# A change to a kernel

A Trainium2 kernel in raw Bass. Each change is traced through the code before it is run; then its result is given, and at the end why.

## The inputs

From the reference program:

~~~python
kernel_name = 'mk_adj_preln_d1_adj_r2_1c3452'
~~~

The reference program's inputs, by name, type and shape:

~~~text
x: float32 [2048, 256]
adj: int32 [2048, 2048]
nodemask: int32 [2048]
L0_gnn_h_target: float32 [2048, 256]
L0_gnn_ln1_scale: float32 [256]
L0_gnn_ln1_bias: float32 [256]
L0_gnn_Wq: float32 [256, 256]
L0_gnn_bq: float32 [256]
L0_gnn_Wk: float32 [256, 256]
L0_gnn_bk: float32 [256]
L0_gnn_Wv: float32 [256, 256]
L0_gnn_bv: float32 [256]
L0_gnn_Wo: float32 [256, 256]
L0_gnn_bo: float32 [256]
L0_gnn_ln2_scale: float32 [256]
L0_gnn_ln2_bias: float32 [256]
L0_gnn_W1: float32 [256, 1024]
L0_gnn_W2: float32 [1024, 256]
~~~

## The kernel

This version passes the check below. Parts that the changes do not touch are left out, as marked.

~~~python
from contextlib import ExitStack
import concourse.bass as bass
from concourse import mybir
F32 = mybir.dt.float32
BF16 = mybir.dt.bfloat16
I32 = mybir.dt.int32
U32 = mybir.dt.uint32
ACT = mybir.ActivationFunctionType
ALU = mybir.AluOpType
AX_X = mybir.AxisListType.X
P = 128
HEADS = 8
# ... lines 13 to 17 left out
CHUNK = 512
# ... lines 19 to 31 left out
def graph_attention(nc, x, adj, nodemask, h_target, ln1_scale, ln1_bias, Wq, bq, Wk, bk, Wv, bv, Wo, bo,
                    ln2_scale, ln2_bias, W1, W2, out):
    S, D = x.shape
    FF = W1.shape[1]
    NCH = S // CHUNK
    ST = S // P
    NP = ST // 2
    DC = D // P
# ... lines 40 to 51 left out
    kv_saved = nc.dram_tensor("kv_saved", [S, 2 * D], F32).ap()
    kv_rows = kv_saved.rearrange("(n p) d -> p n d", p=P)
    with ExitStack() as ctx:
        def sb(name, shape, dt, scope=ctx):
            return scope.enter_context(nc.sbuf_tensor(name, shape, dt))
        def sem(name):
            return ctx.enter_context(nc.semaphore(name))
        def psum(name):
            return ctx.enter_context(nc.psum_tensor(name, [P, 2, CHUNK], F32))
        wide, lines, small, turned = psum("wide"), psum("lines"), psum("small"), psum("turned")
        query_ps, far_query = lines[:, 0, 0:D], lines[:, 0, D:2 * D]
        acc = lines[:, 1, 0:WIDE]
        weights = small[:, 1, 0:PLACES * HEADS]
        words = small[:, 0, 0:2 * P].rearrange("p (t w) -> p t w", w=P)
        shifted = small[:, 1, 0:D]
        moved_ps = small[:, 1, 352:352 + 2 * (REST + 2)].rearrange("p (t r) -> p t r", r=REST + 2)
        offsets_ps = small[:, 1, 384:388].rearrange("p (k t) -> p k t", t=2)
        context_ps, attended_ps = turned[:, 0, 0:D], turned[:, 0, D:2 * D]
        VECTORS = (ln1_scale, ln1_bias, bo, ln2_scale, ln2_bias, bv)
        NV = DC * len(VECTORS) + ST
        ident = sb("ident", [P, P], F32)
        powers = sb("powers", [P, ST, P], BF16)
        before = sb("before", [P, P], F32)
# ... lines 75 to 95 left out
        newton = sb("newton", [P, TILES, 1], F32)
        rstd = sb("rstd", [P, ST, 1], F32)
        shift_t = sb("shift_t", [P, ST, 1], F32)
        rstd_t = sb("rstd_t", [P, ST, 1], F32)
        stats_y = sb("stats_y", [P, 2, 6], F32)
        moments_y = sb("moments_y", [P, 2, 2, 2], F32)
        rstd_y = sb("rstd_y", [P, 2, 2, 1], F32)
        minus_half = sb("minus_half", [P, TILES], F32)
        shift_y = sb("shift_y", [P, 2, 2, 1], F32)
        bk_row = sb("bk_row", [P, D], F32)
        bq_row = sb("bq_row", [P, D], F32)
        wq = sb("wq", [P, DC, D], F32)
# ... lines 108 to 114 stand in the diff
        sorted_keys = sb("sorted_keys", [P, ST, KEYS + 3], F32)
        index = sb("index", [P, ST, KEYS], I32)
        bound = sb("bound", [P, ST, PLACES], F32)
        far_valid_t = sb("far_valid_t", [P, 2, REST], F32)
        over = sb("over", [P, ST], F32)
        moved = sb("moved", [P, 2, REST + 2], F32)
        far_rank = sb("far_rank", [P, 2], F32)
        picked = sb("picked", [P, 2, REST], F32)
        far_key = sb("far_key", [P, ST], F32)
        far_index = sb("far_index", [P, ST], I32)
        counted = sb("counted", [P, ST], F32)
        bad = sb("bad", [P, 3 * ST + 4], F32)
# ... lines 127 to 130 left out
        adjacency = sb("adjacency", [P, TILES, S], BF16, main)
# ... lines 132 to 136 left out
        owner_from = sb("owner_from", [P, 2, P], F32, main)
        owner_T = sb("owner_T", [P, 2, 2, P], F32, main)
        with ExitStack() as late:
            near = sb("near", [P, RING, PLACES, 2 * D], F32, late)
            logits = sb("logits", [P, PLACES, HEADS], F32, late)
            values = sb("values", [P, PLACES, WIDE], F32, late)
            context = sb("context", [P, D], F32, late)
            context_T = sb("context_T", [P, DC, P], F32, late)
            y = sb("y", [P, TILES, D], F32, late)
            xr = sb("xr", [P, 2, 2, D], F32, late)
            with ExitStack() as last:
                yT = sb("yT", [P, 2, DC, 2 * P], F32, last)
# ... lines 149 to 155 stand in the diff
            wkv = sb("wkv", [P, DC, 2 * D], F32, early)
            kv_out = sb("kv_out", [P, 2, TILES, 2 * D], F32, early)
        main.close()
        with ExitStack() as slow:
            slow_logits = sb("slow_logits", [P, 2, S // 2], F32, slow)
            slow_turn = sb("slow_turn", [P, ST, P], F32, slow)
            slow_k = sb("slow_k", [P, ST, D], F32, slow)
            slow_kT = sb("slow_kT", [P, GROUPS, S], F32, slow)
# ... lines 164 to 170 stand in the diff
            slow_context = sb("slow_context", [P, GROUPS, P], F32, slow)
            slow_x = sb("slow_x", [P, D], F32, slow)
            slow_y = sb("slow_y", [P, D], F32, slow)
            slow_yT = sb("slow_yT", [P, DC, P], F32, slow)
            slow_hidden = sb("slow_hidden", [P, FC, P], F32, slow)
            slow_result = sb("slow_result", [P, D], F32, slow)
            slow_gamma = sb("slow_gamma", [P, D], F32, slow)
            slow_beta = sb("slow_beta", [P, D], F32, slow)
        x_in = [sem(f"x_in{c}") for c in range(NCH)]
        x_in_half = [sem(f"x_in_half{h}") for h in range(HALF)]
        ht_in = [sem(f"ht_in{c}") for c in range(NCH)]
        wkv_in = sem("wkv_in")
# ... lines 183 to 211 left out
        t_affine = sem("t_affine")
# ... lines 213 to 223 left out
        indexed = sem("indexed")
        bounded = sem("bounded")
        shared = sem("shared")
        offset_made = sem("offset_made")
        moved_made = sem("moved_made")
        near_in = [sem(f"near_in{i}") for i in range(RING)]
        far_in = [sem(f"far_in{i}") for i in range(RING)]
        query_in = sem("query_in")
        far_query_in = sem("far_query_in")
        scored = sem("scored")
        exped = sem("exped")
        weighed = sem("weighed")
# ... lines 236 to 242 stand in the diff
        measured = sem("measured")
        rooted_y = sem("rooted_y")
        normed_y = sem("normed_y")
        y_turned = sem("y_turned")
        y_affine = sem("y_affine")
        widened = sem("widened")
        gelu_out = sem("gelu_out")
        narrowed = sem("narrowed")
        x_again = [sem("x_again_even"), sem("x_again_odd")]
        finished = sem("finished")
        stored = [sem("stored_even"), sem("stored_odd")]
# ... lines 254 to 259 left out
        slow_q_in = sem("slow_q_in")
# ... lines 261 to 275 left out
        slow_mixed = sem("slow_mixed")
# ... lines 277 to 283 left out
        gate = {n: sem(f"gate_{n}") for n in ("sp", "pool", "act", "dve", "pe")}
# ... lines 285 to 291 left out
        def pair_of(e):
            return slice(2 * e, 2 * e + 2)
        def row_vector(v):
            return v.rearrange("(o d) -> o d", o=1).to_broadcast([P, D])
        def query_bank(e):
            return e % 2 if e < NP - 2 else 1
# ... lines 298 to 316 left out
        def pair_in(n, first):
            e = (n - first) // 2
            return e if (n - first) % 2 == 0 and 0 <= e < NP else None
        def levelled_in(n):
            return pair_in(n, -4)
        def ranked_in(n):
            return pair_in(n, -3)
        def owned_in(n):
            return pair_in(n, -2)
        def shared_in(n):
            return pair_in(n, -1)
        def normed_in(n):
            return pair_in(n, 2)
        def widened_in(n):
            return pair_in(n, 3)
        def narrowed_in(n):
# ... lines 333 to 338 stand in the diff
        def _(sp):
            for h in range(HALF):
                sp.dma_start(xs[:, half_of(h), :], x_rows[:, half_of(h), :]).then_inc(x_in_half[h], 16)
            sp.dma_start(xs[:, rows_of(1), :], x_rows[:, rows_of(1), :]).then_inc(x_in[1], 16)
            sp.dma_start(wkv[:, :, 0:D], Wk.rearrange("(c p) n -> p c n", p=P)).then_inc(wkv_in, 16)
            sp.dma_start(wkv[:, :, D:2 * D], Wv.rearrange("(c p) n -> p c n", p=P)).then_inc(wkv_in, 16)
            sp.dma_start(xs[:, rows_of(2), :], x_rows[:, rows_of(2), :]).then_inc(x_in[2], 16)
            sp.dma_start(bk_row[:], row_vector(bk)).then_inc(rows_in, 16)
            sp.dma_start(xs[:, rows_of(3), :], x_rows[:, rows_of(3), :]).then_inc(x_in[3], 16)
            sp.dma_start(bq_row[:], row_vector(bq)).then_inc(rows_in, 16)
            sp.dma_start(wo[:], Wo.rearrange("(c p) n -> p c n", p=P)).then_inc(wo_in, 16)
            sp.dma_start(ht[:, rows_of(0), :], ht_rows[:, rows_of(0), :]).then_inc(ht_in[0], 16)
            sp.dma_start(wq[:], Wq.rearrange("(c p) n -> p c n", p=P)).then_inc(wq_in, 16)
            for c in range(1, NCH):
                sp.dma_start(ht[:, rows_of(c), :], ht_rows[:, rows_of(c), :]).then_inc(ht_in[c], 16)
            for c in range(NCH - 1):
# ... lines 355 to 357 left out
            final = NCH - 1
# ... lines 359 to 367 left out
            for e in range(2):
                sp.dma_start(xr[:, e], x_rows[:, pair_of(e), :]).then_inc(x_again[e], 16)
            for e in range(NP):
                sp.wait_ge(finished, 2 * (e + 1))
                sp.dma_start(out_rows[:, pair_of(e), :], result[:, e % 2]).then_inc(stored[e % 2], 16)
                if e + 2 < NP:
                    sp.dma_start(xr[:, e % 2], x_rows[:, pair_of(e + 2), :]).then_inc(x_again[e % 2], 16)
            general = load_flag(sp, "sp")
            for parity in range(2):
                sp.wait_ge(stored[parity], 16 * NP // 2)
            with sp.If(general):
                sp.dma_start(slow_k[:], kv_rows[:, :, 0:D]).then_inc(slow_loaded, 16)
                sp.dma_start(slow_v[:], kv_rows[:, :, D:2 * D]).then_inc(slow_loaded, 16)
                sp.dma_start(slow_gamma[:], row_vector(ln2_scale)).then_inc(slow_loaded, 16)
                sp.dma_start(slow_beta[:], row_vector(ln2_bias)).then_inc(slow_loaded, 16)
                sp.sem_inc(slow_stored, 16)
                with sp.Fori(0, ST) as j:
                    sp.wait_ge(slow_scored, j * HEADS + 1)
                    sp.sem_inc(gate["sp"], 1)
                    sp.wait_ge(slow_summed, j + 1)
# ... lines 388 to 394 stand in the diff
                    sp.sem_inc(gate["sp"], 1)
                    sp.dma_start(out_rows[:, bass.ds(j, 1), :].rearrange("p o d -> p (o d)"), slow_result[:]
                                 ).then_inc(slow_stored, 16)
                sp.wait_ge(slow_stored, 16 * (ST + 1))
        @block.gpsimd
        def _(pool):
            def load_adj(m):
                if m >= TILES:
                    pool.wait_ge(worded, m // 2 - 1)
                pool.dma_start(adjacency[:, m % TILES, :], adj_rows[m]).then_inc(adj_in[m % TILES], 16)
            def roots_of(ts, signal, done, variance, mean, root, centre):
                nc.gpsimd.tensor_tensor(root[:, ts, :], variance, minus_half[:, 0:ts.stop - ts.start, None], ALU.pow
# ... lines 407 to 419 left out
            def root_target(c):
                ts, done = rows_of(c), ROOTS_T * c
                pool.wait_ge(norm_t, TARGET_STEPS * (c + 1))
                nc.gpsimd.tensor_scalar(rstd_t[:, ts, :], second_t[:, ts, 1:2], EPS, None, ALU.add).then_inc(rooted_t, 1)
                pool.wait_ge(rooted_t, done + 1)
                roots_of(ts, rooted_t, done + 1, rstd_t[:, ts, :], second_t[:, ts, 0:1], rstd_t, shift_t)
            def root_pair(e):
# ... lines 427 to 429 left out
                nc.gpsimd.tensor_scalar(rstd_y[:, e % 2], moments_y[:, e % 2, :, 1:2], EPS, None, ALU.add
# ... lines 431 to 440 left out
            nc.gpsimd.memset(ident[:], 0.0).then_inc(made, 1)
            pool.dma_start(vec_rows[NV - ST:NV, :], nodemask.rearrange("(n p) -> n p", p=P)).then_inc(nodes_in, 16)
            pool.wait_ge(made, 1)
            nc.gpsimd.affine_select(out=ident[:], in_=ident[:], compare_op=ALU.not_equal, fill=1.0, base=0,
                                    pattern=[[-1, P]], channel_multiplier=1).then_inc(made, 1)
            nc.gpsimd.memset(minus_half[:], -0.5).then_inc(made, 1)
            nc.gpsimd.memset(powers[:], 0.0).then_inc(made, 1)
# ... lines 448 to 466 left out
            for b in range(ST):
                nc.gpsimd.affine_select(out=powers[:, b, :], in_=powers[:, b, :], compare_op=ALU.not_equal,
# ... lines 469 to 478 left out
            def gather(n, slots):
                for s in slots:
# ... lines 481 to 485 left out
                    pool.indirect_dma_start(
                        out=near[:, n % RING, s, :], out_offset=None, in_=kv_saved,
                        in_offset=bass.IndirectOffsetOnAxis(ap=ids.bitcast(U32), axis=0),
                        bounds_check=S - 1, oob_is_err=False
# ... lines 490 to 513 left out
            with pool.If(general):
                pool.wait_ge(slow_loaded, 16 * 4)
                with pool.Fori(0, ST) as j:
                    pool.wait_ge(slow_masked, j * (PAIRS * HEADS) + 1)
                    pool.sem_inc(gate["pool"], 1)
                    pool.dma_start(slow_adj[:].rearrange("p a s -> p (a s)"),
                                   adj_rows[bass.ds(j, 1)].rearrange("o p s -> (o p) s")).then_inc(slow_adj_in, 16)
        @block.scalar
        def _(act):
# ... lines 523 to 545 left out
            def normalise_target(c):
                act.wait_ge(rooted_t, ROOTS_T * (c + 1))
                for t in range(c * TILES, (c + 1) * TILES):
                    nc.scalar.activation(ht[:, t, :], ht[:, t, :], ACT.Identity, bias=shift_t[:, t, :],
                                         scale=rstd_t[:, t, :]).then_inc(normed_t, 1)
            def source_affine(c):
# ... lines 552 to 556 left out
                for d in range(DC):
                    nc.scalar.activation(hsT[:, c % 2, d, :], wide[:, d, :], ACT.Identity, bias=beta1[:, d:d + 1],
# ... lines 559 to 561 left out
                    c, t = n // TILES, n % TILES
                    if n == 0:
                        act.wait_ge(nodes_made, 1)
                    if c >= 2 and t == 0:
                        act.wait_ge(kv_stored[c % 2], 16)
                    act.wait_ge(kv_projected, n + 1)
                    nc.scalar.activation(kv_out[:, c % 2, t, D:2 * D], turned[:, n % 2, 0:D], ACT.Copy,
                                         scale=nodes[:, n:n + 1]).then_inc(v_out, 1)
            def target_affine(c):
                act.wait_ge(t_turned, c + 1)
                if c == 0:
                    act.wait_ge(rest_made, 2)
# ... lines 574 to 579 stand in the diff
                act.wait_ge(adj_in[m % TILES], 16 * (m // TILES + 1))
                nc.scalar.activation(adjacency[:, m % TILES, :], adjacency[:, m % TILES, :], ACT.Square,
                                     accum_out=squares[:, m:m + 1]).then_inc(squared, 1)
            def place_query(n):
                act.wait_ge(q_out, n // 2 + 1)
                if n:
                    act.wait_ge(scored, SCORE_STEPS * (n - 1) + 2)
                else:
                    act.wait_ge(k_out, ST)
                nc.scalar.copy(query_ps, q_rows[:, n, :]).then_inc(query_in, 1)
            act.wait_ge(made, 2)
            load_exp(0)
# ... lines 592 to 623 left out
            nc.scalar.mul(wq[:], wq[:], QSCALE).then_inc(q_scaled, 1)
            values_out(11)
            square(2)
            values_out(12)
            square(3)
            values_out(13, 14, 15)
            target_affine(0)
            normalise_target(2)
            target_affine(1)
            place_query(0)
            normalise_target(3)
            target_affine(2)
# ... lines 636 to 641 stand in the diff
                    act.wait_ge(weighed, n)
                nc.scalar.activation(weights, logits[:].rearrange("p s h -> p (s h)"), ACT.Exp).then_inc(exped, 1)
            def weights_to_sum(n):
                if n:
                    act.wait_ge(summed_up, n)
                nc.scalar.activation(values[:, :, D:WIDE], logits[:], ACT.Exp).then_inc(exped, 1)
            def divide(n):
                act.wait_ge(inverted, n + 1)
                if n:
                    act.wait_ge(context_turned, n)
                for h in range(HEADS):
                    hs = slice(h * HD, (h + 1) * HD)
                    nc.scalar.activation(context[:, hs], acc[:, hs], ACT.Copy, scale=sums_inverse[:, n, h:h + 1]
# ... lines 655 to 667 left out
                                         bias=beta2_col[:, d:d + 1], scale=gamma2_col[:, d:d + 1]
                                         ).then_inc(y_affine, 1)
            def gelu(e, parts):
                for f in parts:
                    act.wait_ge(widened, FC // 2 * e + f + 1)
                    if e and f == 0:
                        act.wait_ge(narrowed, 2 * e)
                    nc.scalar.activation(hidden[:, 2 * f:2 * f + 2, :],
                                         wide[:, f % 2, :].rearrange("p (f t) -> p f t", f=2), ACT.Gelu_apprx_tanh
                                         ).then_inc(gelu_out, 1)
            def copy_context(n):
                act.wait_ge(context_turned, n + 1)
# ... lines 680 to 685 stand in the diff
                    act.wait_ge(y_turned, n // 2 - 1)
                nc.scalar.copy(y[:, n % TILES, :], attended_ps).then_inc(y_copied, 1)
            for n in range(0, ROUNDS, 2):
                e = narrowed_in(n)
                if 0 < n <= ST:
                    divide(n - 1)
                if n + 1 < ST:
                    place_query(n + 1)
                if e is not None:
# ... lines 695 to 700 stand in the diff
                        load_exp(n)
                if n < ST:
                    exponentials(n)
                if n and n + FIRST_SQUARES < ST:
                    square(n + FIRST_SQUARES)
                if 0 < n <= ST:
# ... lines 707 to 712 stand in the diff
                m = n + 1
                e = widened_in(m)
                if m + 1 < ST:
                    place_query(m + 1)
                if e is not None:
                    affine_pair(e)
                if m <= ST:
                    divide(m - 1)
                if m < ST:
# ... lines 722 to 729 stand in the diff
                    copy_y(m - 1)
                if m + FIRST_SQUARES < ST:
                    square(m + FIRST_SQUARES)
            general = load_flag(act, "act")
            with act.If(general):
                act.wait_ge(slow_loaded, 16 * 4)
                for g in range(GROUPS):
                    for half in range(2):
                        act.wait_ge(slow_k_turned, 2 * g + half + 1)
                        nc.scalar.copy(slow_kT[:, g, half * (S // 2):(half + 1) * (S // 2)],
                                       (wide if half == 0 else lines)[:].rearrange("p a t -> p (a t)")
                                       ).then_inc(slow_k_out, 1)
# ... lines 742 to 744 left out
                with act.Fori(0, ST) as j:
                    act.wait_ge(slow_q_turned, j + 1)
                    act.sem_inc(gate["act"], 1)
                    nc.scalar.copy(slow_qT[:].rearrange("p g t -> p (g t)"), small[:, 0, 0:D]).then_inc(slow_q_out, 1)
                    for h in range(HEADS):
# ... lines 750 to 752 left out
                        for b in range(2):
                            nc.scalar.copy(slow_turn[:, b * (ST // 2):(b + 1) * (ST // 2), :],
                                           (wide, lines)[b][:].rearrange("p a (i t) -> p (a i) t", t=P)
                                           ).then_inc(slow_copied, 1)
                        if h % PER == PER - 1:
                            act.wait_ge(slow_done, j * HEADS + h + 1)
                            nc.scalar.copy(slow_context[:, h // PER, :], turned[:, 0, 0:P]).then_inc(slow_out, 1)
                    act.wait_ge(slow_y_turned, j + 1)
                    nc.scalar.copy(slow_yT[:].rearrange("p d t -> p (d t)"), small[:, 1, 0:DC * P]
                                   ).then_inc(slow_y_out, 1)
                    act.wait_ge(slow_widened, j + 1)
                    for b in range(2):
                        nc.scalar.activation(slow_hidden[:, b * (FC // 2):(b + 1) * (FC // 2), :],
                                             wide[:, b, :].rearrange("p (f t) -> p f t", t=P),
                                             ACT.Gelu_apprx_tanh).then_inc(slow_gelu, 1)
        @block.vector
        def _(dve):
# ... lines 770 to 786 left out
            def norm_rows(ts, base, tiles):
                dve.wait_ge(rectified, ts.stop)
                row_stats(xs, ts.start, second, ts.start, norm_h, base, tiles)
                nc.vector.tensor_scalar(spread[:, ts, :], moments[:, ts, 1:2], EPS, EPS * EPS, ALU.mult, ALU.add
                                        ).then_inc(norm_h, 1)
                dve.wait_ge(norm_h, base + 2 * tiles + 1)
                nc.vector.tensor_tensor(spread[:, ts, :], spread[:, ts, :], second[:, ts, 1:2], ALU.add
# ... lines 794 to 798 left out
            def norm_target(c):
                dve.wait_ge(ht_in[c], 16)
                row_stats(ht, c * TILES, second_t, c * TILES, norm_t, TARGET_STEPS * c)
            def keys_out(c, ts):
# ... lines 803 to 806 left out
                for t in ts:
                    n = c * TILES + t
                    dve.wait_ge(kv_projected, n + 1)
                    nc.vector.scalar_tensor_tensor(out=kv_out[:, c % 2, t, 0:D], in0=lines[:, n % 2, 0:D],
                                                   scalar=nodes[:, n:n + 1], in1=bk_row[:], op0=ALU.mult, op1=ALU.add
                                                   ).then_inc(k_out, 1)
            def queries_out(e):
# ... lines 814 to 816 left out
                nc.vector.tensor_tensor(q_rows[:, pair_of(e), :],
                                        turned[:, query_bank(e), :].rearrange("p (t d) -> p t d", t=2),
                                        bq_row[:, None, :].to_broadcast([P, 2, D]), ALU.add).then_inc(q_out, 1)
            def make_rest():
                dve.wait_ge(rest_projected, 1)
                nc.vector.tensor_tensor(added_col[:], bo_col, small[:, 1, 0:DC], ALU.add).then_inc(rest_made, 1)
                dve.wait_ge(rest_made, 1)
                nc.vector.tensor_tensor(rest_col[:], added_col[:], beta1, ALU.add).then_inc(rest_made, 1)
# ... lines 825 to 828 left out
            def make_counts():
# ... lines 830 to 835 left out
                nc.vector.tensor_scalar(count1[:], count0[:], 1.0, None, ALU.add).then_inc(counts_made, 1)
# ... lines 837 to 873 left out
            def make_index(e):
                ts = pair_of(e)
                nc.vector.tensor_scalar(index[:, ts, :], sorted_keys[:, ts, 0:KEYS].bitcast(I32), 16, None,
                                        ALU.logical_shift_right).then_inc(indexed, 1)
                nc.vector.tensor_scalar(bound[:, ts, 0:SLOTS], sorted_keys[:, ts, 0:SLOTS], BIG, -BIG / 2, ALU.mult, ALU.add
# ... lines 879 to 881 left out
                nc.vector.tensor_scalar(index[:, ts, :], index[:, ts, :], -FIRST_KEY, 0 if first else None, ALU.add,
                                        *([ALU.max] if first else [])).then_inc(indexed, 1)
            def share_a(e):
                ts, done = pair_of(e), SHARE_STEPS * e
# ... lines 886 to 888 left out
                nc.vector.tensor_reduce(over[:, ts], far_valid_t[:], AX_X, ALU.add).then_inc(shared, 1)
            def take_offsets(e):
                dve.wait_ge(offset_made, e + 1)
                nc.vector.tensor_copy(sorted_keys[:, pair_of(e), OFF:END + 1:2], offsets_ps.rearrange("p k t -> p t k")
# ... lines 893 to 907 left out
            def take_shared(e):
                ts, done = pair_of(e), SHARE_STEPS * e
# ... lines 910 to 912 left out
                nc.vector.tensor_scalar(far_rank[:], moved[:, :, REST], -1.0, lane[:, 0:1], ALU.mult, ALU.add
# ... lines 914 to 924 left out
                nc.vector.tensor_scalar(far_index[:, ts], far_index[:, ts], -FIRST_KEY, 0 if first else None, ALU.add,
                                        *([ALU.max] if first else [])).then_inc(shared, 1)
                nc.vector.tensor_scalar(bound[:, ts, SLOTS], far_key[:, ts], BIG, -BIG / 2, ALU.mult, ALU.add
# ... lines 928 to 940 left out
            nc.vector.tensor_copy(columns[:], small[:, 1, 0:NV]).then_inc(columns_made, 1)
# ... lines 942 to 998 left out
            def sum_scores(n):
# ... lines 1000 to 1003 left out
                nc.vector.tensor_reduce(logits[:],
                                        near[:, n % RING, :, 0:D].rearrange("p s (h i) -> p s h i", i=HD), AX_X, ALU.add
# ... lines 1006 to 1032 left out
            def finish(e):
# ... lines 1034 to 1036 left out
                for t in range(2):
                    n = 2 * e + t
                    dve.wait_ge(narrowed, 2 * e + 2)
                    nc.vector.scalar_tensor_tensor(out=result[:, e % 2, t, :], in0=turned[:, 1, t * D:(t + 1) * D],
                                                   scalar=nodes[:, n:n + 1], in1=xr[:, e % 2, t, :], op0=ALU.mult,
                                                   op1=ALU.add).then_inc(finished, 1)
            def test_ranges():
# ... lines 1044 to 1053 left out
                nc.vector.tensor_reduce(counted[:], every, AX_X, ALU.add).then_inc(tested, 1)
# ... lines 1055 to 1063 left out
            def make_flag():
                dve.wait_ge(bad_turned, 1)
                nc.vector.tensor_reduce(bad_one[:], small[0:1, 1, 0:P], AX_X, ALU.max).then_inc(tested, 1)
# ... lines 1067 to 1116 left out
            with dve.If(general):
# ... lines 1118 to 1120 left out
                with dve.Fori(0, ST) as j:
# ... lines 1122 to 1127 left out
                    for h in range(HEADS):
# ... lines 1129 to 1131 left out
                        for b in range(2):
                            nc.vector.scalar_tensor_tensor(out=slow_logits[:, b], in0=slow_adj[:, b], scalar=MASKED,
                                                           in1=(wide, lines)[b][:].rearrange("p a t -> p (a t)"),
                                                           op0=ALU.mult, op1=ALU.add).then_inc(slow_masked, 1)
                        dve.wait_ge(slow_masked, j * (PAIRS * HEADS) + 2 * h + 3)
                        nc.vector.tensor_reduce(slow_max[:, 0:1], row, AX_X, ALU.max).then_inc(slow_maxed, 1)
                        dve.wait_ge(slow_maxed, j * (2 * HEADS) + 2 * h + 1)
                        nc.vector.tensor_scalar(slow_max[:, 1:2], slow_max[:, 0:1], -1.0, None, ALU.mult
                                                ).then_inc(slow_maxed, 1)
                        dve.wait_ge(slow_exped, n + 1)
                        nc.vector.tensor_reduce(slow_sum[:, 0:1], row, AX_X, ALU.add).then_inc(slow_scaled, 1)
                        dve.wait_ge(slow_scaled, j * (3 * HEADS) + 3 * h + 1)
                        nc.vector.reciprocal(slow_sum[:, 1:2], slow_sum[:, 0:1]).then_inc(slow_scaled, 1)
                        dve.wait_ge(slow_scaled, j * (3 * HEADS) + 3 * h + 2)
                        nc.vector.tensor_scalar(slow_logits[:], slow_logits[:], slow_sum[:, 1:2], None, ALU.mult
                                                ).then_inc(slow_scaled, 1)
                    dve.wait_ge(slow_x_in, j * 16 + 16)
                    dve.sem_inc(gate["dve"], 1)
# ... lines 1150 to 1156 stand in the diff
                    dve.sem_inc(gate["dve"], 1)
                    nc.vector.bn_aggr(second[:, 0, :], stats[:, 0, :]).then_inc(slow_mixed, 1)
                    dve.wait_ge(slow_mixed, base + 3)
                    nc.vector.tensor_scalar(sv, second[:, 0, 1:2], EPS, None, ALU.add).then_inc(slow_mixed, 1)
                    dve.wait_ge(slow_mixed, base + 4)
                    nc.vector.tensor_scalar(sr.bitcast(I32), sv.bitcast(I32), 1, None, ALU.arith_shift_right
                                           ).then_inc(slow_mixed, 1)
                    dve.wait_ge(slow_mixed, base + 5)
                    nc.vector.tensor_scalar(sr.bitcast(I32), sr.bitcast(I32), -1, RSQRT_GUESS, ALU.mult, ALU.add
                                           ).then_inc(slow_mixed, 1)
                    dve.wait_ge(slow_mixed, base + 6)
                    for k in range(NEWTON):
                        nc.vector.tensor_tensor(sn, sr, sr, ALU.mult).then_inc(slow_mixed, 1)
                        dve.wait_ge(slow_mixed, base + 7 + 3 * k)
                        nc.vector.scalar_tensor_tensor(out=sn, in0=sv, scalar=-0.5, in1=sn, op0=ALU.mult, op1=ALU.mult
                                                      ).then_inc(slow_mixed, 1)
                        dve.wait_ge(slow_mixed, base + 8 + 3 * k)
                        nc.vector.scalar_tensor_tensor(out=sr, in0=sn, scalar=1.5, in1=sr, op0=ALU.add, op1=ALU.mult
                                                      ).then_inc(slow_mixed, 1)
                        dve.wait_ge(slow_mixed, base + 9 + 3 * k)
                    nc.vector.tensor_scalar(y_, y_, second[:, 0, 0:1], sr, ALU.subtract, ALU.mult
                                           ).then_inc(slow_mixed, 1)
                    dve.wait_ge(slow_mixed, base + 7 + 3 * NEWTON)
                    nc.vector.tensor_tensor(y_, y_, slow_gamma[:], ALU.mult).then_inc(slow_mixed, 1)
                    dve.wait_ge(slow_mixed, base + 8 + 3 * NEWTON)
                    nc.vector.tensor_tensor(y_, y_, slow_beta[:], ALU.add).then_inc(slow_mixed, 1)
                    dve.wait_ge(slow_mixed, base + 9 + 3 * NEWTON)
                    nc.vector.tensor_scalar(y_, y_, nodes[:, bass.ds(j, 1)], None, ALU.mult).then_inc(slow_mixed, 1)
                    dve.wait_ge(slow_mixed, base + 10 + 3 * NEWTON)
                    dve.wait_ge(slow_stored, j * 16 + 16)
                    dve.sem_inc(gate["dve"], 1)
                    nc.vector.tensor_tensor(slow_result[:], y_, slow_x[:], ALU.add).then_inc(slow_mixed, 1)
                    dve.wait_ge(slow_mixed, base + 11 + 3 * NEWTON)
                    dve.wait_ge(slow_narrowed, j + 1)
                    nc.vector.tensor_tensor(slow_result[:], lines[:, 0, 0:D], slow_result[:], ALU.add
                                            ).then_inc(slow_summed, 1)
        @block.tensor
        def _(pe):
            def turn(dst, src, t0, signal, ready):
                for t in range(TILES):
                    pe.wait_ge(ready, t0 + t + 1)
                    for d in range(DC):
                        mm = pe.transpose(dst[:, d, t * P:(t + 1) * P], src[:, t0 + t, d * P:(d + 1) * P], ident[:])
                mm.then_inc(signal, 1)
            def turn_source(c):
                if c:
                    pe.wait_ge(x_affine, DC * c)
                turn(wide, xs, c * TILES, x_turned, normed_h)
            def turn_target(c):
                if c == 0:
                    pe.wait_ge(x_affine, DC * NCH)
                else:
                    pe.wait_ge(t_affine, DC * c)
                turn(wide, ht, c * TILES, t_turned, normed_t)
# ... lines 1211 to 1225 left out
            def query_pair(e):
                c = e // 2
                pe.wait_ge(q_scaled, 2)
                pe.wait_ge(t_affine, DC * (c + 1))
                if e < 2:
                    pe.wait_ge(k_out, ST)
                    pe.wait_ge(v_out, ST)
                else:
                    pe.wait_ge(q_out, e if query_bank(e - 1) == query_bank(e) else e - 1)
                for t in range(2):
                    n = 2 * e + t
                    for d in range(DC):
# ... lines 1238 to 1243 stand in the diff
                for d in range(DC):
                    mm = pe.matmul(shifted, added_col[:, d:d + 1].to_broadcast([P, P]), wq[:, d, :],
                                   start=(d == 0), stop=(d == DC - 1))
                mm.then_inc(bias_projected, 1)
            def project_rest():
                pe.wait_ge(wo_in, 16)
                pe.wait_ge(columns_made, 1)
                for g in range(DC):
                    for d in range(DC):
                        mm = pe.matmul(small[:, 1, g:g + 1], wo[:, d, g * P:(g + 1) * P], bv_col[:, d:d + 1],
                                       start=(d == 0), stop=(d == DC - 1))
                mm.then_inc(rest_projected, 1)
            def put_in_words(e):
# ... lines 1257 to 1262 left out
                for b in range(ST):
                    mm = pe.matmul(words, powers[:, b, :], adjacency[:, at:at + 2, b * P:(b + 1) * P],
                                   start=(b == 0), stop=(b == ST - 1))
                mm.then_inc(worded, 1)
            def make_offsets(e):
# ... lines 1268 to 1271 left out
                for k, triangle in enumerate((before, upto)):
                    mm = pe.matmul(offsets_ps[:, k, :], triangle[:], over[:, pair_of(e)], start=True, stop=True)
# ... lines 1274 to 1290 left out
            pe.transpose(small[:, 1, 0:NV], vec_rows[:], ident[0:NV, 0:NV]).then_inc(columns_turned, 1)
            def warm_up(products_):
                for n in range(products_):
                    pe.matmul(turned[:, 1, :], ident[:], ident[:, None, :].to_broadcast([P, TILES, P]), start=True, stop=True)
# ... lines 1295 to 1312 left out
            make_offsets(0)
            put_in_words(1)
            query_pair(0)
            move_shared(0)
            query_pair(1)
            turn_target(1)
            query_pair(2)
            spread_query(0)
            query_pair(3)
            turn_target(2)
            query_pair(4)
            make_offsets(1)
# ... lines 1325 to 1330 stand in the diff
                if n:
                    pe.wait_ge(divided, HEADS * n)
                for s in range(SLOTS):
                    pe.matmul(acc, ident[:], values[:, s, :], start=(s == 0), stop=False)
                pe.wait_ge(shared, SHARE_STEPS * (n // 2) + 15 + n % 2)
                pe.matmul(acc, owner_T[:, n // 2 % 2, n % 2, :], values[:, SLOTS, :], start=False, stop=True
                          ).then_inc(summed_up, 1)
            def turn_context(n):
                pe.wait_ge(divided, HEADS * (n + 1))
                if n:
                    pe.wait_ge(y_copied, n)
# ... lines 1342 to 1354 stand in the diff
            def turn_y(e):
                pe.wait_ge(normed_y, 2 * (e + 1))
                pe.wait_ge(y_copied, 2 * e + 2)
                for t in range(2):
                    at = (2 * e + t) % TILES
                    for d in range(DC):
                        mm = pe.transpose(turned[:, 0, d * 2 * P + t * P:d * 2 * P + (t + 1) * P],
                                          y[:, at, d * P:(d + 1) * P], ident[:])
                mm.then_inc(y_turned, 1)
            def widen(e, parts):
                pe.wait_ge(y_affine, DC * (e + 1))
                if e == 0:
                    pe.wait_ge(w12_in, 32)
                for f in parts:
                    if e or f >= 2:
                        pe.wait_ge(gelu_out, FC // 2 * e + f - 1)
                    for half in range(2):
                        fs = slice((2 * f + half) * P, (2 * f + half + 1) * P)
                        for d in range(DC):
                            mm = pe.matmul(wide[:, f % 2, half * 2 * P:(half + 1) * 2 * P], w1[:, d, fs], yT[:, e % 2, d, :],
                                           start=(d == 0), stop=(d == DC - 1))
                    mm.then_inc(widened, 1)
            def narrow(e, t):
                if t == 0:
                    if e:
                        pe.wait_ge(finished, 2 * e)
                    else:
                        pe.wait_ge(q_out, NP)
# ... lines 1383 to 1387 left out
                for d in range(DC):
                    mm = pe.matmul(dst[:, d * P:(d + 1) * P], yT[:, e % 2, d, ts], ident[:], start=False,
                                   stop=(d == DC - 1))
                mm.then_inc(narrowed, 1)
            for n in range(0, ROUNDS, 2):
                e = narrowed_in(n)
                if 0 < n <= ST:
                    turn_context(n - 1)
                if n + 1 < ST:
                    spread_query(n + 1)
                if 0 < n <= ST:
                    attend(n - 1)
                if e is not None:
                    narrow(e, 0)
                w = levelled_in(n)
                if w is not None and n:
# ... lines 1404 to 1409 stand in the diff
                if e is not None:
                    narrow(e, 1)
                s = owned_in(n)
                if s is not None:
                    move_shared(s)
                if n == 0:
                    query_pair(NP - 2)
                m = n + 1
                e = widened_in(m)
                if m + 1 < ST:
                    spread_query(m + 1)
                if m <= ST:
                    turn_context(m - 1)
                if e is not None:
                    widen(e, (0,))
                if m <= ST:
                    attend(m - 1)
                if e is not None:
# ... lines 1428 to 1433 stand in the diff
                if n == 0:
                    query_pair(NP - 1)
                if e is not None:
                    widen(e, (2, 3))
                if m == ST + 1:
                    pe.wait_ge(tested, 11)
                    pe.transpose(small[0:1, 1, 0:P], bad_all[:], ident[:]).then_inc(bad_turned, 1)
            general = load_flag(pe, "pe")
            with pe.If(general):
                pe.wait_ge(slow_loaded, 16 * 4)
                for g in range(GROUPS):
                    for half in range(2):
                        if g:
                            pe.wait_ge(slow_k_out, half + 1)
                        for i in range(ST // 2):
                            mm = pe.transpose((wide if half == 0 else lines)[:, i // TILES, i % TILES * P:(i % TILES + 1) * P],
                                              slow_k[:, half * (ST // 2) + i, g * P:(g + 1) * P], ident[:])
# ... lines 1451 to 1454 left out
                with pe.Fori(0, ST) as j:
                    pe.wait_ge(slow_q_in, j * 32 + 32)
                    pe.wait_ge(slow_summed, j + 1)
                    for g in range(GROUPS):
                        mm = pe.transpose(small[:, 0, g * P:(g + 1) * P], slow_q[:, g * P:(g + 1) * P], ident[:])
                    mm.then_inc(slow_q_turned, 1)
                    pe.wait_ge(slow_q_out, j + 1)
                    for h in range(HEADS):
                        g, head = h // PER, slice(HD * (h % PER), HD * (h % PER) + HD)
                        pe.wait_ge(slow_copied, j * (2 * HEADS) + 2 * h + 1)
                        for b in range(2 * PAIRS):
                            mm = pe.matmul((wide, lines)[b // 2][:, b % 2, :], slow_qT[head, g, :],
# ... lines 1467 to 1469 left out
                        pe.wait_ge(slow_scaled, j * (3 * HEADS) + 3 * h + 3)
                        for i in range(ST):
                            b, at = i // (ST // 2), i % (ST // 2)
                            mm = pe.transpose((wide, lines)[b][:, at // TILES, at % TILES * P:(at % TILES + 1) * P],
                                              slow_logits[:, b, at * P:(at + 1) * P], ident[:])
                        mm.then_inc(slow_turned, 1)
                        pe.wait_ge(slow_copied, j * (2 * HEADS) + 2 * h + 3)
                        if h % PER == 0:
                            pe.wait_ge(slow_out, j * GROUPS + h // PER + 1)
                        for i in range(ST):
                            mm = pe.matmul(turned[head, 0, 0:P], slow_v[:, i, h * HD:(h + 1) * HD], slow_turn[:, i, :],
                                           start=(i == 0), stop=(i == ST - 1))
# ... lines 1482 to 1491 stand in the diff
                        mm = pe.transpose(small[:, 1, d * P:(d + 1) * P], slow_y[:, d * P:(d + 1) * P], ident[:])
                    mm.then_inc(slow_y_turned, 1)
                    pe.wait_ge(slow_y_out, j + 1)
                    for f in range(FC):
                        for d in range(DC):
                            mm = pe.matmul(wide[:, f // TILES, f % TILES * P:(f % TILES + 1) * P],
                                           w1[:, d, f * P:(f + 1) * P], slow_yT[:, d, :],
                                           start=(d == 0), stop=(d == DC - 1))
                    mm.then_inc(slow_widened, 1)
                    pe.wait_ge(slow_gelu, j * 2 + 2)
                    for f in range(FC):
                        mm = pe.matmul(lines[:, 0, 0:D], slow_hidden[:, f, :], w2[:, f, :],
# ... lines 1504 to 1524 left out
~~~

## The check

Each version is built for the chip and then run in the instruction-level simulator with its race detector on. The run must end, and the outputs must be finite and agree with the reference within bounds. A version can fail by a data race, a semaphore race, a deadlock, NaN or inf, wrong values, a read of memory that it has not written, or a refusal by the build. The simulator fills memory that was never written with NaN and refuses most reads of bytes that still belong to an earlier tile. The race detector takes semaphore waits and drains, with what follows from them, as order. Queue order serves between TensorE's matmuls and transposes, except in the row-tile case below; on another engine it does not order a compute instruction's write after an earlier compute instruction's read, whatever the distance. It also counts as data races, when nothing orders them, two engines on one PSUM bank and 32-partition quadrant, reads included; two matmuls from different row tiles of one tiling mode into one bank and quadrant; and two Pool instructions in which different Q7 cores both read or both write the same 16 partitions, the cores being counted from each operand's start partition. A wait on an engine's compute instruction covers its earlier compute instructions. Most reads of SBUF or PSUM bytes last written under another tensor's name are refused, padding included.

## Change 1, to the kernel above

~~~diff
--- before.py
+++ after.py
@@ -108,7 +108,7 @@
         wo = sb("wo", [P, DC, D], F32)
         w1 = sb("w1", [P, DC, FF], F32)
         w2 = sb("w2", [P, FC, D], F32)
-        ht2 = sb("ht2", [P, DC, S], F32)
+        ht = sb("ht", [P, ST, D], F32)
         q_rows = sb("q_rows", [P, ST, D], F32)
         sums_inverse = sb("sums_inverse", [P, ST, HEADS], F32)
         squares = sb("squares", [P, ST], F32)
@@ -149,7 +149,7 @@
                 hidden = sb("hidden", [P, FC, 2 * P], F32, last)
                 result = sb("result", [P, 2, 2, D], F32, last)
             with ExitStack() as targets:
-                ht = sb("ht", [P, ST, D], F32, targets)
+                ht2 = sb("ht2", [P, DC, S], F32, targets)
         with ExitStack() as early:
             xs = sb("xs", [P, ST, D], F32, early)
             hsT = sb("hsT", [P, 2, DC, CHUNK], F32, early)
@@ -164,7 +164,7 @@
             slow_v = sb("slow_v", [P, ST, D], F32, slow)
             slow_q = sb("slow_q", [P, D], F32, slow)
             slow_qT = sb("slow_qT", [P, GROUPS, P], F32, slow)
-            slow_ht = sb("slow_ht", [P, DC, P], F32, slow)
+            slow_ht = sb("slow_ht", [P, D], F32, slow)
             slow_adj = sb("slow_adj", [P, 2, S // 2], BF16, slow)
             slow_max = sb("slow_max", [P, 2], F32, slow)
             slow_sum = sb("slow_sum", [P, 2], F32, slow)
@@ -236,7 +236,10 @@
         summed_up = sem("summed_up")
         inverted = sem("inverted")
         divided = sem("divided")
+        restored = sem("restored")
+        rows_kept = sem("rows_kept")
         context_turned = sem("context_turned")
+        seeded = sem("seeded")
         context_out = sem("context_out")
         attended = sem("attended")
         y_copied = sem("y_copied")
@@ -333,6 +336,9 @@
             return pair_in(n, 4)
         def finished_in(n):
             return pair_in(n, 6)
+        KEPT_FIRST = 4
+        def kept_in(n):
+            return range(KEPT_FIRST + 2 * n, min(KEPT_FIRST + 2 * n + 2, NP))
         FIRST_SQUARES = 5
         FIRST_ADJ = 5
         @block.sync
@@ -388,7 +394,7 @@
                     sp.sem_inc(gate["sp"], 1)
                     sp.dma_start(slow_q[:], q_rows[:, bass.ds(j, 1), :].rearrange("p o d -> p (o d)")
                                  ).then_inc(slow_q_in, 16)
-                    sp.dma_start(slow_ht[:], ht2[:, :, bass.ds(j * P, P)]).then_inc(slow_q_in, 16)
+                    sp.dma_start(slow_ht[:], ht[:, bass.ds(j, 1), :].rearrange("p o d -> p (o d)")).then_inc(slow_q_in, 16)
                     sp.dma_start(slow_x[:], x_rows[:, bass.ds(j, 1), :].rearrange("p o d -> p (o d)")
                                  ).then_inc(slow_x_in, 16)
                     sp.wait_ge(slow_summed, j + 2)
@@ -574,6 +580,9 @@
                 for d in range(DC):
                     nc.scalar.activation(ht2[:, d, cols_of(c)], wide[:, d, :], ACT.Identity,
                                          bias=rest_col[:, d:d + 1], scale=gamma1[:, d:d + 1]).then_inc(t_affine, 1)
+            def keep_rows(e):
+                act.wait_ge(restored, e + 1)
+                nc.scalar.copy(ht[:, pair_of(e), :].rearrange("p t d -> p (t d)"), wide[:, e % 2, :]).then_inc(rows_kept, 1)
             def load_exp(at):
                 nc.scalar.activation(warm[:, at:at + 1], ident[:, 0:1], ACT.Exp).then_inc(warmed, 1)
             def square(m):
@@ -636,6 +645,8 @@
             square(4)
             target_affine(3)
             square(5)
+            for e in range(KEPT_FIRST):
+                keep_rows(e)
             def exponentials(n):
                 act.wait_ge(scored, SCORE_STEPS * (n + 1))
                 if n:
@@ -680,6 +691,9 @@
                 if n:
                     act.wait_ge(attended, n)
                 nc.scalar.copy(context_T[:].rearrange("p d t -> p (d t)"), context_ps).then_inc(context_out, 1)
+            def seed_residual(n):
+                act.wait_ge(context_out, n + 1)
+                nc.scalar.copy(attended_ps, ht[:, n, :]).then_inc(seeded, 1)
             def copy_y(n):
                 act.wait_ge(attended, n + 1)
                 if n >= TILES:
@@ -695,6 +709,7 @@
                     gelu(e, (2,))
                 if 0 < n <= ST:
                     copy_context(n - 1)
+                    seed_residual(n - 1)
                 if e is not None:
                     gelu(e, (3,))
                     if n < ST:
@@ -707,6 +722,8 @@
                     copy_y(n - 1)
                 if n < ST:
                     weights_to_sum(n)
+                for e in kept_in(n):
+                    keep_rows(e)
                 e = normed_in(n)
                 if e is not None:
                     norm_pair(e)
@@ -722,8 +739,11 @@
                     exponentials(m)
                 if m <= ST:
                     copy_context(m - 1)
+                    seed_residual(m - 1)
                 if m < ST:
                     weights_to_sum(m)
+                for e in kept_in(m):
+                    keep_rows(e)
                 if e is not None:
                     gelu(e, (0, 1))
                 if m <= ST:
@@ -1150,7 +1170,8 @@
                     y_, sv, sn, sr = slow_y[:], spread[:, 0, :], newton[:, 0, :], rstd[:, 0, :]
                     base = j * SLOW_MIX
                     dve.wait_ge(slow_attended, j + 1)
-                    nc.vector.tensor_copy(y_, small[:, 0, 0:D]).then_inc(slow_mixed, 1)
+                    dve.wait_ge(slow_q_in, j * 32 + 32)
+                    nc.vector.tensor_tensor(y_, small[:, 0, 0:D], slow_ht[:], ALU.add).then_inc(slow_mixed, 1)
                     dve.wait_ge(slow_mixed, base + 1)
                     nc.vector.bn_stats(stats[:, 0, :], y_).then_inc(slow_mixed, 1)
                     dve.wait_ge(slow_mixed, base + 2)
@@ -1238,6 +1259,16 @@
                         mm = pe.matmul(turned[:, query_bank(e), t * D:(t + 1) * D], ht2[:, d, n * P:(n + 1) * P], wq[:, d, :],
                                        start=(d == 0), stop=(d == DC - 1))
                 mm.then_inc(q_projected, 1)
+            def restore_rows(e):
+                pe.wait_ge(t_affine, DC * NCH)
+                if e >= 2:
+                    pe.wait_ge(rows_kept, e - 1)
+                for t in range(2):
+                    n = 2 * e + t
+                    for d in range(DC):
+                        mm = pe.matmul(wide[:, e % 2, t * D + d * P:t * D + (d + 1) * P], ht2[:, d, n * P:(n + 1) * P],
+                                       ident[:], start=True, stop=True)
+                mm.then_inc(restored, 1)
             def project_bias():
                 pe.wait_ge(q_scaled, 2)
                 pe.wait_ge(rest_made, 2)
@@ -1325,6 +1356,8 @@
             query_pair(5)
             turn_target(3)
             put_in_words(2)
+            for e in range(KEPT_FIRST):
+                restore_rows(e)
             def sum_up(n):
                 pe.wait_ge(exped, 2 * (n + 1))
                 pe.wait_ge(weighed, n + 1)
@@ -1342,13 +1375,11 @@
                 if normed_in(n) is not None:
                     pe.wait_ge(y_affine, DC * (normed_in(n) + 1))
                 for d in range(DC):
-                    mm = pe.transpose(context_ps[:, d * P:(d + 1) * P], context[:, d * P:(d + 1) * P], ident[:])
-                mm.then_inc(context_turned, 1)
+                    pe.transpose(context_ps[:, d * P:(d + 1) * P], context[:, d * P:(d + 1) * P], ident[:])
+                pe.matmul(attended_ps, powers[:, 0, :], powers[:, 0:2, :], start=True, stop=False).then_inc(context_turned, 1)
             def attend(n):
                 pe.wait_ge(context_out, n + 1)
-                for d in range(DC):
-                    pe.matmul(attended_ps[:, d * P:(d + 1) * P], ht2[:, d, n * P:(n + 1) * P], ident[:],
-                              start=(d == 0), stop=False)
+                pe.wait_ge(seeded, n + 1)
                 for d in range(DC):
                     mm = pe.matmul(attended_ps, context_T[:, d, :], wo[:, d, :], start=False, stop=(d == DC - 1))
                 mm.then_inc(attended, 1)
@@ -1404,6 +1435,8 @@
                     put_in_words(w)
                 if n < ST:
                     sum_up(n)
+                for k in kept_in(n):
+                    restore_rows(k)
                 c = normed_in(n)
                 if c is not None:
                     turn_y(c)
@@ -1428,6 +1461,8 @@
                     widen(e, (1,))
                 if m < ST:
                     sum_up(m)
+                for k in kept_in(m):
+                    restore_rows(k)
                 r = ranked_in(m)
                 if r is not None:
                     make_offsets(r)
@@ -1482,10 +1517,8 @@
                         mm.then_inc(slow_done, 1)
                     pe.wait_ge(slow_out, j * GROUPS + GROUPS + 1)
                     for d in range(DC):
-                        pe.matmul(small[:, 0, d * P:(d + 1) * P], slow_ht[:, d, :], ident[:], start=(d == 0), stop=False)
-                    for d in range(DC):
                         mm = pe.matmul(small[:, 0, 0:D], slow_context[:, d, :], wo[:, d, :],
-                                       start=False, stop=(d == DC - 1))
+                                       start=(d == 0), stop=(d == DC - 1))
                     mm.then_inc(slow_attended, 1)
                     pe.wait_ge(slow_mixed, j * SLOW_MIX + SLOW_MIX)
                     for d in range(DC):
~~~

### Trace

1. Hunks in order.
- `ht` moves to the outer scope; `ht2` moves to `targets`, a sibling of `last` (`yT`, `hidden`, `result`).
- `slow_ht` becomes [P, D].
- New semaphores `restored`, `rows_kept`, `seeded`; new helper `kept_in` with KEPT_FIRST = 4.
- SP slow loop loads a row tile of `ht` into `slow_ht`.
- ACT gains `keep_rows` (reads `wide[:, e % 2]`, writes `ht`), called in the prologue and the rounds, and `seed_residual` (writes `attended_ps`), called in the rounds.
- DVE slow loop adds `slow_ht` while it evacuates `small[:, 0, 0:D]`.
- PE gains `restore_rows` (`ht2` to `wide`), and a dummy matmul in `turn_context`.
- `attend` loses its identity matmuls and gains a wait on `seeded`; the slow attended group loses its identity matmuls.

2. Sizes. `rows_of(3)` and CHUNK = 512 give S = 2048, ST = 16, NP = 8; D = 256 and DC = 2 fit the bank halves. `ht` is 16*256*4 = 16 KiB, `ht2` is 2*2048*4 = 16 KiB. They trade equal places, so there is no growth. `slow_ht` is 1 KiB before and after.

3. Does `ht2` in `targets` meet live bytes early? The old `ht` there was filled by SP DMAs with no wait, beside `xs`, `wkv` and the projection buffers, so that range cannot be shared with `early` bytes in use. `ht2` is written later, in `target_affine(0)`. The other sharers are `yT`, `hidden` and `result`.

4. When is `ht2` last read? `kept_in(0)` = 4, 5; `kept_in(1)` = range(6, 8); `kept_in(2)` = range(8, 8), empty, and later rounds are empty too. So `restore_rows(7)` runs in m = 1, and `query_pair(NP - 1)` ends that same round. The first write to `yT` is `affine_pair(0)` at `widened_in(3)`, behind `y_turned` from `turn_y(0)` at n = 2. PE order puts those transposes after every `ht2` read. `hidden` waits `widened` and `result` waits `narrowed`, both later still. Overlay closed.

5. `ht` overwritten by `keep_rows`: are old readers done? `turn_target(3)` precedes `restore_rows(0)` on PE, and `keep_rows(e)` has `act.wait_ge(restored, e + 1)`. DVE statistics come before `rooted_t`, which ACT awaited. ACT's own in-place normalisation reaches PE by `normed_t` and returns by `t_turned`. Every earlier access is ordered.

6. Restored values. `matmul(wide..., ht2[:, d, n*P:...], ident)` gives [token, feature]. Columns t*256 + d*128 fill one bank of 512. Each matmul is its own `start=True, stop=True` on disjoint columns; clearing bits keeps data. The copy reads "p (t d)" in the same layout. Values are those which `attend` used to put in PSUM, rest bias included.

7. `wide` hazards. e = 0, 1: `pe.wait_ge(t_affine, DC * NCH)` = 8, so `target_affine(3)` has finished reading. e = 2: `rows_kept` >= 1, e = 3: >= 2, e = 7: >= 6, exactly the reader of the same bank (e - 2). Copies in one bank overlap PE writes only in the other. Then `widen(0, (0,))` waits `y_affine` 2, an ACT instruction later than `keep_rows(7)`, which covers it. Lines 1211-1225 and 1274-1290 are left out; no printed line uses `wide` in rounds 0 and 1 otherwise.

8. Deadlock in the prologue? PE: `turn_target(3)`, `put_in_words(2)`, restores 0 to 3. ACT: `target_affine(3)`, `square(5)`, keeps 0 to 3. Even if the words need squares 4 and 5, these precede the keeps. `restore_rows(2)` needs keep 0, which needs restore 0: already issued. No cycle.

9. Rounds. ACT n = 0: `weights_to_sum(0)`, then keep 4, 5. PE: `sum_up(0)` needs `exped` 2, already supplied, then restore 4 (>= 3) and 5 (>= 4), both from the prologue. In m = 1, ACT runs `place_query(2)`, `divide(0)`, `exponentials(1)`, `copy_context(0)`, seed 0, `weights_to_sum(1)`, keep 6, 7. PE runs `turn_context(0)`, `attend(0)`, `sum_up(1)` (`exped` 4, `divided` 8, both before the keeps), restore 6 (>= 5), 7 (>= 6). The DVE's round order is left out, but the queries for n + 1 are placed before ACT blocks, so no printed wait points back.

10. Dummy matmul. Output is 256 fp32 columns; stationary is `powers[:, 0, :]`, moving `powers[:, 0:2, :]`, both bf16, 2 x 128 columns. A 2-D output with a 3-D moving operand is also the form in `warm_up`. `powers` is zero-filled on Pool, and `put_in_words` has consumed it on PE already. Its finite product is discarded. Does `start=True` harm `context_ps` in the same bank? The Trainium skill's PSUM page says only bits are cleared and data stays readable, so the copy gets the transposes. `context_turned` now rides on the last instruction and covers the transposes.

11. Does the ACT seed survive? The same page warns that ACT writes do not set the bits and that a later matmul adds onto such data only where the bit is set. The dummy sets all 256 columns on all quadrants. Between it and `attend` PE issues `spread_query` (`far_query` is in `lines`) or `widen` (`wide`); `query_pair(6)` and `(7)` use `turned` bank 1, and `narrow` comes after `attend` or goes to bank 1 as `finish` reads it. Nothing clears `turned` bank 0. `attend` uses `start=False` throughout, giving seed plus context times `wo`.

12. Order around the seed. Tile 0: `copy_context(0)` waits `context_turned` 1; the seed waits `context_out` 1; PE waits `context_out` and `seeded` 1. Tile 7 is the same with 8, and 15 with 16. The earlier `attended_ps` reader is `copy_y(n-1)`, awaited by `pe.wait_ge(y_copied, n)` before the dummy. `turn_y` fills bank 0 too, and `turn_context` waits `y_affine`; for n = 2 that is DC*1. Bank conflict: PE is out of bank 0 while ACT works there, and DVE reads only bank 1 in the rounds after n = 0. `query_pair(4)` left bank 0 to DVE, but `query_pair(6)` waited `q_out` >= 6 before `turn_context(0)`.

13. Same-engine read after write: the seed reads `ht` rows that ACT copied, which queue order would not cover. Pairs 6 and 7 have no direct wait on `rows_kept` 7 or 8. The wait `act.wait_ge(context_out, n + 1)` is on a later ACT instruction and covers earlier ones, so even tile 15 is ordered. Tile 0 likewise, its row kept in the prologue.

14. Slow path. `ht` lies outside `main`, so slow tensors do not cover it, and SP gets there after the `finished`/`stored` chain. Each j adds 32 to `slow_q_in`, both DMAs awaited in full by `j * 32 + 32`. Reloading `slow_ht` follows `slow_summed` j + 2, a later DVE instruction than the add. The add has one PSUM and one SBUF input, legal, and still gives one `slow_mixed` step. The PE group now starts at d = 0. Nothing stale.

15. Weighing: every suspicion closes in printed lines. The riskiest new access is the ACT seed in `attended_ps` under an accumulating matmul; it is closed by the `start=True` dummy in `turn_context` and by `pe.wait_ge(seeded, n + 1)`. Residual doubt lies in left-out users of `wide` and in DVE order. The forecast is a pass.

Verdict before the run: it passes the check (chance of passing: 85 in 100).

### Result

The version deadlocked.

~~~text
DeadlockException: Deadlock detected!
simulate(): machine quiescent with 9 timeline(s) still parked — deadlock:
  Core 0: ACT waits for PE, PE waits for ACT.
  The program has branches, so an instruction said to be still to come may never run.
  Core 0: ACT is stuck at I-1206 (EventSemaphore, just before kernel.py:686): widened (Sem187) is 0 and must be >= 29. PE I-3894 (Matmult, kernel.py:1405) would add 1, but comes 55 instructions after I-3827, where PE is stuck; 31 more instructions would add to it.
  Core 0: PE is stuck at I-3827 (EventSemaphore, just before kernel.py:1378): divided (Sem174) is 8 and must be >= 16. ACT I-1216 (Activation, kernel.py:665) would add 1, but comes 7 instructions after I-1206, where ACT is stuck; 119 more instructions would add to it.
  Core 0: SP is stuck at I-88 (DMACopy, kernel.py:378): finished (Sem192) is 0 and must be >= 2. DVE I-2562 (TensorScalarPtr, kernel.py:1060) would add 1, but comes 127 instructions after I-2341, where DVE is stuck; 15 more instructions would add to it.
  Core 0: DVE is stuck at I-2341 (EventSemaphore, just before kernel.py:1040): exped (Sem170) is 4 and must be >= 5. ACT I-1234 (Activation, kernel.py:654) would add 1, but comes 22 instructions after I-1206, where ACT is stuck; 27 more instructions would add to it.
  Core 0: PL is stuck at I-460 (TensorScalarPtr, kernel.py:436): measured (S
~~~

## Trying a fix

ACT waits for `widened` >= 29 while it is 0. In `gelu`, the wait is `FC // 2 * e + f + 1`. With `FC // 2` = 4, 29 is e = 7, f = 0, far too early. In round m = 1, `e = widened_in(m)` is None. The added `for e in kept_in(m):` then runs over 6 and 7 and leaves `e` = 7, so `if e is not None:` calls `gelu(7, (0, 1))`. PE is in the next round, held by `divided` >= 16 in `turn_context(1)`; ACT's `divide(1)` stands behind the stuck `gelu`. DVE and SP follow; the message is cut at PL. The loops need a name of their own, as the `k` loops on PE have. The even-round loop has the same slip, harmless only because `e = normed_in(n)` follows; it is renamed too.

~~~diff
--- before.py
+++ after.py
@@ -723,6 +723,6 @@
                 if n < ST:
                     weights_to_sum(n)
-                for e in kept_in(n):
-                    keep_rows(e)
+                for k in kept_in(n):
+                    keep_rows(k)
                 e = normed_in(n)
                 if e is not None:
@@ -743,6 +743,6 @@
                 if m < ST:
                     weights_to_sum(m)
-                for e in kept_in(m):
-                    keep_rows(e)
+                for k in kept_in(m):
+                    keep_rows(k)
                 if e is not None:
                     gelu(e, (0, 1))
~~~

With `k` in the loops, `e` stays None in round 1, so ACT skips `gelu` and reaches `divide(1)`, which supplies `divided` 16. In later rounds `kept_in` is empty and `e` was never disturbed. No semaphore count, space or instruction order else changes. The remaining risk is a fault hidden behind the deadlock: the seeded accumulation, the overlay of `ht2`, or the slow path. The printed waits order these, so a pass is likely. Chance of passing: 86 in 100.

The patched version passed the check.

The pass confirms that the rebound `e` alone made the deadlock; the patched version was not run on a chip. The patch cures the fault: the stray `gelu(7, (0, 1))` is no longer emitted in round 1. It adds no wait and gives up no part of the change. The even-round rename was not tested alone, and by the code it alters nothing emitted. Whether the check's inputs take the `general` branch is not printed, so the pass need not bear out the slow path that the try counted among its risks.

## Why change 1 failed

The rule is Python's: a `for` loop binds its variable in the enclosing function, and the value outlives the loop. Before the change nothing stood between `e = widened_in(m)` and the `gelu` test that rebound `e`. A chip would hang too: the Trainium skill's hang page names unsatisfiable semaphore waits as a cause, and ACT's queue is in order.

The trace in hindsight. Step 9 failed. It listed ACT's m = 1 work up to "keep 6, 7" and stopped, assuming that the following `if e is not None:` still tested the value of `widened_in(1)`. Its conclusion that no printed wait points back is therefore false: the wait on `widened` in the stray `gelu` does. The diff prints the loop directly above that test, and the PE block's loops over `kept_in` use `k`, a contrast that pointed to the slip.

Step 7 is false in saying that no printed line uses `wide` in rounds 0 and 1 otherwise: the `gelu` call emitted in round 1 reads it. Step 15's claim that every suspicion closes falls with these. The deciding steps 4 to 6 and 10 to 13, on the overlay of `ht2`, the restored rows, the `has_written` argument and the order around the seed, agree with the printed lines, and the patched version passed with those parts unchanged.

To carry over. When a loop is inserted into an unrolled schedule, carry every Python variable it binds to its next use in the same function, above all one later tested with `is not None`. Trace the round past the inserted call, not only up to it.
